# A change to a kernel

A Trainium2 kernel in raw Bass. Each change is traced through the code before it is run; then its result is given, and at the end why.

## The inputs

From the reference program:

~~~python
kernel_name = 'mk_macaron_d1_jaxref_r8_06abbe'
_drawn_inputs = setup_inputs
def setup_inputs(seed: int=0):
    np.random.seed(seed)
    _w = jnp.asarray
    def _L0_attn_setup():
        import jax, jax.numpy as jnp
        import numpy as np
        EMBED = 128
        HEADS = 16
        key = jax.random.key(seed)
        ks = jax.random.split(key, 6)
        N, S = (1, 512)
        half = EMBED // 2
        x = jax.random.normal(ks[0], (N, S, EMBED), dtype=jnp.float32)
        Wq = jax.random.normal(ks[1], (half, half), dtype=jnp.float32) * 0.02
        Wk = jax.random.normal(ks[2], (half, half), dtype=jnp.float32) * 0.02
        Wv = jax.random.normal(ks[3], (half, half), dtype=jnp.float32) * 0.02
        Wo = jax.random.normal(ks[4], (EMBED, half), dtype=jnp.float32) * 0.02
        bo = jnp.zeros((EMBED,), dtype=jnp.float32)
        return {'x': x, 'Wq': Wq, 'Wk': Wk, 'Wv': Wv, 'Wo': Wo, 'bo': bo}
    _L0_attn_in = _L0_attn_setup()
    def _L0_ffn_setup():
        import jax, jax.numpy as jnp
        import numpy as np
        E, TOP_K, D, H = (8, 2, 128, 256)
        B, S = (2, 256)
        key = jax.random.key(seed)
        ks = jax.random.split(key, 10)
        s = 0.02
        return {'x': jax.random.normal(ks[0], (B, S, D), dtype=jnp.float32), 'gate_w': jax.random.normal(ks[1], (E, D), dtype=jnp.float32) * s, 'gate_b': jnp.zeros((E,), dtype=jnp.float32), 'w0': jax.random.normal(ks[2], (E, H, D), dtype=jnp.float32) * s, 'b0': jnp.zeros((E, H), dtype=jnp.float32), 'w1': jax.random.normal(ks[3], (E, H, D), dtype=jnp.float32) * s, 'b1': jnp.zeros((E, H), dtype=jnp.float32), 'w2': jax.random.normal(ks[4], (E, D, H), dtype=jnp.float32) * s, 'b2': jnp.zeros((E, D), dtype=jnp.float32)}
    _L0_ffn_in = _L0_ffn_setup()
    _d = {'L0_attn_x': _L0_attn_in['x'], 'L0_attn_Wq': _L0_attn_in['Wq'], 'L0_attn_Wk': _L0_attn_in['Wk'], 'L0_attn_Wv': _L0_attn_in['Wv'], 'L0_attn_Wo': _L0_attn_in['Wo'], 'L0_attn_bo': _L0_attn_in['bo'], 'L0_ffn_gate_w': _L0_ffn_in['gate_w'], 'L0_ffn_gate_b': _L0_ffn_in['gate_b'], 'L0_ffn_w0': _L0_ffn_in['w0'], 'L0_ffn_b0': _L0_ffn_in['b0'], 'L0_ffn_w1': _L0_ffn_in['w1'], 'L0_ffn_b1': _L0_ffn_in['b1'], 'L0_ffn_w2': _L0_ffn_in['w2'], 'L0_ffn_b2': _L0_ffn_in['b2']}
    _x0 = _d['L0_attn_x']
    _d['L0_attn_x'] = jax.random.normal(jax.random.fold_in(jax.random.key(seed), 1), (16, 256, 128), dtype=_x0.dtype)
    del _x0
    return _d
def setup_inputs(seed=0):
    import zlib
    import numpy as np
    out = dict(_drawn_inputs(seed))
    spreads = {'L0_attn_bo': (0.0, 0.1),
     'L0_ffn_gate_b': (0.0, 0.1),
     'L0_ffn_b0': (0.0, 0.8),
     'L0_ffn_b1': (0.0, 0.8),
     'L0_ffn_b2': (0.0, 0.1)}
    factors = {'L0_attn_Wq': 8.0,
     'L0_attn_Wk': 8.0,
     'L0_attn_Wv': 8.0,
     'L0_attn_Wo': 8.0,
     'L0_ffn_w0': 8.0,
     'L0_ffn_w1': 8.0,
     'L0_ffn_w2': 7.903}
    for name, (base, spread) in spreads.items():
        noise = np.random.default_rng([zlib.crc32(name.encode()), seed]).standard_normal(out[name].shape)
        drawn = base * np.exp(spread * noise) if base else spread * noise
        out[name] = jnp.asarray(drawn.astype(out[name].dtype))
    for name, factor in factors.items():
        out[name] = (out[name] * factor).astype(out[name].dtype)
    return out
~~~

## The kernel

This version passes the check below. Parts that the changes do not touch are left out, as marked.

~~~python
from contextlib import ExitStack
import concourse.bass as bass
from concourse import mybir
ALU = mybir.AluOpType
ACT = mybir.ActivationFunctionType
AX = mybir.AxisListType
F32 = mybir.dt.float32
F32R = mybir.dt.float32r
BF16 = mybir.dt.bfloat16
U32 = mybir.dt.uint32
I32 = mybir.dt.int32
P = 128
NB, S = 16, 256
TOKENS = NB * S
TILES = TOKENS // P
E, HID = 8, 256
CH = HID // P
UNITS = E * CH
T = 512
TG = T // P
GROUPS = TOKENS // T
NH, DH, HALF = 16, 4, 64
EPS = 1e-5
SLOTS = 256
REGION = TOKENS + SLOTS
LISTED = (2 * TOKENS + E * (SLOTS - 1)) // SLOTS
SPARE = LISTED - 2 * TOKENS // SLOTS
ROWS = E * REGION + SPARE * SLOTS
# ... lines 29 to 35 stand in the diff
def macaron(nc, x, gate_wT, gate_b, w0T, b0T, w1T, b1T, w2T, b2, wqT, wkT, wvT, woT, bo, out):
# ... lines 37 to 44 stand in the diff
        xs = sb("x_tokens", [P, TILES, P])
        ident = sb("ident", [P, P])
        identb = sb("identb", [P, P], BF16)
        before = sb("before", [P, P], BF16)
        ones = sb("ones", [P, P], BF16)
        w_table = sb("w_table", [P, E, WCOLS], F32R)
        b_table = sb("b_table", [P, E, BCOLS])
        wqk_hi, wqk_lo = sb("wqk_hi", [P, P], F32R), sb("wqk_lo", [P, P], F32R)
        wv_hi, wv_lo = sb("wv_hi", [P, HALF], F32R), sb("wv_lo", [P, HALF], F32R)
        wo_hi, wo_lo = sb("wo_hi", [P, P], F32R), sb("wo_lo", [P, P], F32R)
# ... lines 55 to 70 stand in the diff
                  dict(w0=w0T, w1=w1T, w2=w2T, b2=b2, wq=wqT, wk=wkT, wv=wvT, wo=woT, bo=bo, gate_w=gate_wT,
# ... lines 72 to 78 stand in the diff
    def sb(n, shape, dt=F32):
        return c.enter_context(nc.sbuf_tensor(f"route_{n}", shape, dt))
    def sem(n):
# ... lines 82 to 88 stand in the diff
    diff, th = sb("diff", [P, TG]), sb("th", [P, TG])
    pick, prod = sb("pick", [P, GROUPS, 2, TG, E]), sb("prod", [P, 2, TG, E])
    hot = sb("hot", [P, TG, E], BF16)
    gained, run = sb("gained", [P, E]), sb("run", [P, 2, E], BF16)
    place = sb("place", [P, 2, TG])
    w12, rows = sb("w12", [P, 2, 2 * TILES]), sb("rows", [P, 2, 2 * TILES], U32)
    spare = sb("spare", [P, 2])
    over, blocks = sb("over", [P, E, LIMITS]), sb("blocks", [P, E])
# ... lines 97 to 101 left out
    y_at = sb("y_at", [P, 2, GROUPS, 2, TG], U32)
    listed, tail_row = sb("listed", [P, 2, 2], I32), sb("tail_row", [P, 2, E], I32)
    bn_done, stats_ready, vare_ready = sem("bn_done"), sem("stats_ready"), sem("vare_ready")
    rstd_done, xn_ready = sem("rstd_done"), sem("xn_ready")
    xT_ready, xhi_done, xsplit_ready = sem("xT_ready"), sem("xhi_done"), sem("xsplit_ready")
    logits_ready, pre_done, logits_done = sem("logits_ready"), sem("pre_done"), sem("logits_done")
    top_done, diff_ready, index_done, topf_done = sem("top_done"), sem("diff_ready"), sem("index_done"), sem("topf_done")
    tanh_ready, w12_done = sem("tanh_ready"), sem("w12_done")
    match_done, hot_ready, gained_done, run_ready = sem("match_done"), sem("hot_ready"), sem("gained_done"), sem("run_ready")
    pos_ready, prod_done, place_done, rows_ready = sem("pos_ready"), sem("prod_done"), sem("place_done"), sem("rows_ready")
# ... lines 112 to 122 stand in the diff
    def dve_stats(dve, g):
        wait(dve, rstd_done, g - 1)
        for t in range(TG):
            i = nc.vector.bn_stats(stats[:, t, :], xs[:, tile(g, t), :])
# ... lines 127 to 129 left out
        for t in range(TG):
            i = nc.vector.bn_aggr(mv[:, g % 2, t, :], stats[:, t, :])
        i.then_inc(stats_ready, 1)
        dve.wait_ge(stats_ready, g + 1)
        nc.vector.tensor_scalar(vare[:, g % 2], mv[:, g % 2, :, 1], EPS, None, ALU.add).then_inc(vare_ready, 1)
    def pool_rstd(pool, g):
        pool.wait_ge(vare_ready, g + 1)
        wait(pool, xn_ready, g - 1)
        nc.gpsimd.tensor_tensor(rstd[:, g % 2], vare[:, g % 2], const["neg_half"][:], ALU.pow).then_inc(rstd_done, 1)
    def dve_norm(dve, g):
        dve.wait_ge(rstd_done, g + 1)
# ... lines 141 to 154 stand in the diff
        wait(act, logits_ready, g)
        nc.scalar.activation(x_hi[:], ps[:, bank(g), :], ACT.Copy).then_inc(xhi_done, 1)
    def dve_lo(dve, g):
        dve.wait_ge(xhi_done, g + 1)
        nc.vector.tensor_tensor(x_lo[:], ps[:, bank(g), :], x_hi[:].bitcast(F32), ALU.subtract).then_inc(xsplit_ready, 1)
    def pe_logits(pe, g):
        pe.wait_ge(xsplit_ready, g + 1)
        for t in range(TG):
            o = ps[:, bank(g), t * 2 * E:(t + 1) * 2 * E]
            pe.matmul(o, x_hi[:, t * P:(t + 1) * P], const["gw_hl"][:], start=True, stop=False)
            mm = pe.matmul(o, x_lo[:, t * P:(t + 1) * P], const["gw_h0"][:], start=False, stop=True)
        mm.then_inc(logits_ready, 1)
    def dve_top(dve, g):
        dve.wait_ge(logits_ready, g + 1)
        two = ps[:, bank(g), 0:TG * 2 * E].rearrange("p (t n e) -> p t n e", n=2, e=E)
        nc.vector.tensor_tensor(pre[:], two[:, :, 1], const["gb"][:].unsqueeze(1).broadcast_to([P, TG, E]),
                                ALU.add).then_inc(pre_done, 1)
        dve.wait_ge(pre_done, g + 1)
        nc.vector.tensor_tensor(logits[:], two[:, :, 0], pre[:], ALU.add).then_inc(logits_done, 1)
# ... lines 174 to 185 left out
        nc.vector.tensor_copy(top_f[:], top_i[:, :, 0:2]).then_inc(topf_done, 1)
# ... lines 187 to 190 left out
    def dve_weights(dve, g):
        dve.wait_ge(tanh_ready, g + 1)
        cols = slice(g * TG, (g + 1) * TG)
        nc.vector.tensor_scalar(w12[:, 0, cols], th[:], 0.25, 0.25, ALU.mult, ALU.add)
# ... lines 195 to 200 stand in the diff
        dve.wait_ge(match_done, g + 1)
        wait(dve, pos_ready, g)
        nc.vector.tensor_tensor(hot[:], pick[:, g % GROUPS, 0], pick[:, g % GROUPS, 1], ALU.add).then_inc(hot_ready, 1)
        dve.wait_ge(hot_ready, g + 1)
        nc.vector.tensor_reduce(gained[:], hot[:].rearrange("p t e -> p e t"), AX.X, ALU.add).then_inc(gained_done, 1)
        dve.wait_ge(gained_done, g + 1)
        nc.vector.tensor_tensor(run[:, (g + 1) % 2], run[:, g % 2], gained[:], ALU.add).then_inc(run_ready, 1)
    def pe_positions(pe, g):
        pe.wait_ge(hot_ready, g + 1)
        pe.wait_ge(run_ready, g + g // GROUPS + 1)
        o = ps[:, bank(g), 64:64 + TG * E]
        if g % GROUPS == GROUPS - 1:
            pe.wait_ge(run_ready, g + g // GROUPS + 2)
            pe.matmul(ps[:, bank(g), 96:96 + E], const["ones"][:], run[:, GROUPS % 2], start=True, stop=True)
        pe.matmul(o, const["before"][:], hot[:].rearrange("p t e -> p (t e)"), start=True, stop=False)
        for t in range(TG - 1):
            pe.matmul(o[:, (t + 1) * E:], const["ones"][:], hot[:, t].unsqueeze(1).broadcast_to([P, TG - 1 - t, E]),
                      start=False, stop=False)
        mm = pe.matmul(o, const["ones"][:], run[:, g % 2].unsqueeze(1).broadcast_to([P, TG, E]), start=False, stop=True)
        mm.then_inc(pos_ready, 1)
    def dve_positions(dve, g):
        dve.wait_ge(pos_ready, g + 1)
        o = ps[:, bank(g), 64:64 + TG * E].rearrange("p (t e) -> p t e", e=E)
        nc.vector.tensor_tensor(prod[:], pick[:, g % GROUPS], o.unsqueeze(1).broadcast_to([P, 2, TG, E]), ALU.mult).then_inc(prod_done, 1)
        dve.wait_ge(prod_done, g + 1)
        nc.vector.tensor_reduce(place[:], prod[:], AX.X, ALU.add).then_inc(place_done, 1)
        dve.wait_ge(place_done, g + 1)
        nc.vector.scalar_tensor_tensor(out=rows[:, :, g * TG:(g + 1) * TG], in0=top_f[:].rearrange("p t r -> p r t"),
# ... lines 229 to 234 stand in the diff
                nc.gpsimd.indirect_dma_start(out=x_rows[:, :], out_offset=to, in_=xn[:, g % RX, t, :],
                                             in_offset=None).then_inc(sent[g % RX], 16)
    def all_sent(eng, turn):
        for i in range(RX):
            eng.wait_ge(sent[i], 16 * 2 * TG * len(range(i, GROUPS * (turn + 1), RX)))
    def dve_list(dve, turn):
        last = GROUPS * (turn + 1) - 1
        dve.wait_ge(pos_ready, last + 1)
        total, done = ps[:, bank(last), 96:96 + E], 11 * turn
        nc.vector.tensor_tensor(tail_row[:, turn], total, const["base"], ALU.add).then_inc(list_ready, 1)
        nc.vector.tensor_tensor(over[:], total.unsqueeze(2).broadcast_to([P, E, LIMITS]),
                                const["limit"].unsqueeze(1).broadcast_to([P, E, LIMITS]), ALU.is_gt).then_inc(list_step, 1)
        dve.wait_ge(list_step, done + 1)
        nc.vector.tensor_reduce(blocks[:], over[:], AX.X, ALU.add).then_inc(list_step, 1)
        dve.wait_ge(list_step, done + 2)
        nc.vector.tensor_tensor(summed[:], blocks[:].unsqueeze(1).broadcast_to([P, E, E]),
                                const["upto"].rearrange("p (a b) -> p a b", b=E), ALU.mult).then_inc(list_step, 1)
        nc.vector.tensor_scalar(skip[:], blocks[:], -float(SLOTS), float(REGION), ALU.mult, ALU.add).then_inc(list_step, 1)
# ... lines 253 to 261 left out
        nc.vector.tensor_scalar(listed[:, turn, 1:2], expert[:], float(E - 1), None, ALU.min).then_inc(list_ready, 1)
        dve.wait_ge(list_step, done + 9)
        nc.vector.tensor_tensor(listed[:, turn, 0:1], start[:], const["first_row"], ALU.add).then_inc(list_ready, 1)
        nc.vector.scalar_tensor_tensor(out=closed[:], in0=ends[:], scalar=-float(SLOTS), in1=const["base"],
                                       op0=ALU.mult, op1=ALU.add).then_inc(list_step, 1)
        dve.wait_ge(list_step, done + 10)
        nc.vector.scalar_tensor_tensor(out=gap[:], in0=blocks[:], scalar=float(SLOTS), in1=closed[:],
                                       op0=ALU.mult, op1=ALU.add).then_inc(list_step, 1)
    def dve_find(dve, turn):
        dve.wait_ge(list_step, 11 * (turn + 1))
        nc.vector.tensor_tensor(gaps[:], pick[:].rearrange("p g r t e -> p (g r t) e"),
                                gap[:].unsqueeze(1).broadcast_to([P, GROUPS * 2 * TG, E]), ALU.mult).then_inc(find_step, 1)
        dve.wait_ge(find_step, 2 * turn + 1)
        nc.vector.tensor_reduce(moved[:], gaps[:], AX.X, ALU.add).then_inc(find_step, 1)
        dve.wait_ge(find_step, 2 * turn + 2)
        own = rows[:, :, turn * TILES:(turn + 1) * TILES].rearrange("p r (g t) -> p g r t", t=TG)
        nc.vector.tensor_tensor(y_at[:, turn], own, moved[:].rearrange("p (g r t) -> p g r t", r=2, t=TG),
                                ALU.subtract).then_inc(found, 1)
# ... lines 280 to 298 stand in the diff
    yT_ready, rows_done = sem("yT_ready"), sem("rows_done")
    m = {}
# ... lines 301 to 307 stand in the diff
        sb("x_lo", [P, 2, SLOTS], F32R)
        sb("silu", [P, 2, CH, SLOTS])
        sb("act", [P, 2, CH, SLOTS])
        sb("act_hi", [P, AR, CH, SLOTS], F32R)
# ... lines 312 to 329 stand in the diff
            wait(pe, free, CH * (j - 1))
            for k in range(CH):
                o = ps[:, bank, k * SLOTS:(k + 1) * SLOTS]
                pe.matmul(o, w[:, w_hi + k * P:w_hi + (k + 1) * P], hi, start=True, stop=False)
                pe.matmul(o, w[:, w_hi + k * P:w_hi + (k + 1) * P], lo, start=False, stop=False)
                mm = pe.matmul(o, w[:, w_lo + k * P:w_lo + (k + 1) * P], hi, start=False, stop=True)
            mm.then_inc(ready, 1)
    def pe_second(pe, j):
        pe.wait_ge(hi_done, j + 1)
        wait(pe, y_copied, j)
        w, o = m["w"][:, j % WR], ps[:, Y, 0:SLOTS]
        for k in range(CH):
# ... lines 342 to 345 left out
        for k in range(CH):
            mm = pe.matmul(o, w[:, W2H + k * P:W2H + (k + 1) * P], m["act_lo"][:, j % AR, k], start=False, stop=(k == CH - 1))
        mm.then_inc(y_ready, 1)
    def pe_rows(pe, j):
        pe.wait_ge(y_copied, j + 1)
        wait(pe, rows_done, j)
        for i in range(2):
            mm = pe.transpose(ps[:, YT, i * P:(i + 1) * P], m["y"][:, j % 2, i * P:(i + 1) * P], const["ident"][:])
        mm.then_inc(yT_ready, 1)
    def pe(pe, turn):
        js, own = steps(turn, AHEAD, ROW_LAG)
# ... lines 357 to 365 left out
    def act_silu(act, j, k):
        act.wait_ge(h1_ready, j + 1)
        wait(act, act_done, CH * (j - 1))
        nc.scalar.activation(m["silu"][:, j % 2, k], ps[:, H1[j % 2], k * SLOTS:(k + 1) * SLOTS], ACT.Silu,
                             bias=m["b"][:, j % WR, B1 + k:B1 + k + 1]).then_inc(silu_done, 1)
    def act_xhi(act, j):
        act.wait_ge(xT_ready, j + 1)
        wait(act, h0_ready, j - 1)
        nc.scalar.activation(m["x_hi"][:, j % 2, :], ps[:, XT, 0:SLOTS], ACT.Copy).then_inc(xhi_done, 1)
    def act_hi(act, j):
        act.wait_ge(act_done, CH * (j + 1))
        wait(act, y_ready, j - AR + 1)
        nc.scalar.activation(m["act_hi"][:, j % AR].rearrange("p k t -> p (k t)"),
                             m["act"][:, j % 2].rearrange("p k t -> p (k t)"), ACT.Copy).then_inc(hi_done, 1)
    def act_y(act, j):
        act.wait_ge(y_ready, j + 1)
        wait(act, yT_ready, j - 1)
        nc.scalar.activation(m["y"][:, j % 2, :], ps[:, Y, 0:SLOTS], ACT.Identity,
# ... lines 384 to 390 stand in the diff
            if j + AHEAD in own:
                act_xhi(act, j + AHEAD)
            if j in own:
                act_hi(act, j)
            if j - Y_LAG in own:
                act_y(act, j - Y_LAG)
    def dve_act(dve, j, k):
        dve.wait_ge(h0_ready, j + 1)
        dve.wait_ge(silu_done, CH * j + k + 1)
        wait(dve, lo_done, j - 1)
        nc.vector.scalar_tensor_tensor(out=m["act"][:, j % 2, k], in0=ps[:, H0[j % 2], k * SLOTS:(k + 1) * SLOTS],
                                       scalar=m["b"][:, j % WR, B0 + k:B0 + k + 1], in1=m["silu"][:, j % 2, k],
                                       op0=ALU.add, op1=ALU.mult).then_inc(act_done, 1)
    def dve_xlo(dve, j):
        dve.wait_ge(xhi_done, j + 1)
        nc.vector.tensor_tensor(m["x_lo"][:, j % 2, :], ps[:, XT, 0:SLOTS], m["x_hi"][:, j % 2, :].bitcast(F32),
                                ALU.subtract).then_inc(xlo_done, 1)
    def dve_lo(dve, j):
        dve.wait_ge(hi_done, j + 1)
        wait(dve, y_ready, j - AR + 1)
        nc.vector.tensor_tensor(m["act_lo"][:, j % AR], m["act"][:, j % 2], m["act_hi"][:, j % AR].bitcast(F32),
# ... lines 412 to 422 stand in the diff
            if j + AHEAD in own:
# ... lines 424 to 464 stand in the diff
    HG = NH // NJ
    KP, KM = 24, 27
    SCALE = float(P // NH) ** -0.5
    UR = NH
    SBK, O, MISC_A, MISC_B = (3, 4), 5, 6, 7
    SA = (0, 1) * 8
    def sb(n, shape, dt=F32):
        return c.enter_context(nc.sbuf_tensor(f"attn_{n}", shape, dt))
    def sem(n):
        return c.enter_context(nc.semaphore(f"attn_{n}"))
    YG = 4
    qa, ka, va = [], [], []
    ones_rows = sb("ones_rows", [3, S], BF16)
    stats, mv = sb("stats", [P, 2, 6]), sb("mv", [P, 2, 2])
    vare, rstd = sb("vare", [P, 2]), sb("rstd", [P, 2])
    xn = sb("xn", [P, 2, 2, HALF])
# ... lines 481 to 489 left out
    xT_ready, xhi_done, xT_split = sem("xT_ready"), sem("xhi_done"), sem("xT_split")
# ... lines 491 to 499 left out
    y_ready, x_updated, bias_added = sem("y_ready"), sem("x_updated"), sem("bias_added")
    gathered, scaled = [sem(f"gathered{i}") for i in range(YG)], sem("scaled")
    summed, combined = sem("summed"), sem("combined")
    def first(v, n=1):
# ... lines 504 to 511 left out
    def misc_uses(s, bank):
        uses = []
        for name in ("project", "xT", "otok0") if bank == MISC_A else ("mT", "otok1", "oTs", "out"):
            b = s + BATCH[name]
            semaphore = dict(project=rem_done, xT=xT_split, otok0=norm_done, mT=mT_copied, otok1=norm_done,
# ... lines 517 to 520 left out
    def misc_free(eng, b, bank, name):
        s = b - BATCH[name]
        before = misc_uses(s - 1, bank)
        uses = before + misc_uses(s, bank)
        at = len(before) + [u[0] for u in misc_uses(s, bank)].index(name)
        if at:
            _, _, semaphore, value = uses[at - 1]
# ... lines 528 to 532 left out
    def pe_cols(pe, b, sl, h):
# ... lines 534 to 538 left out
        for kc in range(2):
            mm = pe.matmul(ps[:, SBK[h % 2], kc * S:(kc + 1) * S], ka[sl][:, h, kc * P:(kc + 1) * P],
# ... lines 541 to 592 left out
    MISC_OTOK = (MISC_A, MISC_B)
# ... lines 594 to 920 left out
        rows = kq_dram[b].rearrange("a i (d h) t -> (a i d) (h t)", d=DH)
# ... lines 922 to 975 left out
    def run():
        nonlocal yg, pt, nm, nmr, mp, mT, oT, rsum, otok, osp, oTs
        with ExitStack() as late:
            def sb(n, shape, dt=F32):
                return late.enter_context(nc.sbuf_tensor(f"attn_{n}", shape, dt))
# ... lines 981 to 1017 left out
            def _(dve):
# ... lines 1019 to 1021 left out
                route["dve_norm"](dve, LAST)
# ... lines 1023 to 1029 left out
            def _(sp):
                sp_before(sp)
                for s in range(NB + 3):
                    sp_step(sp, s, s % 4)
    return dict(run=run)
# ... lines 1035 to 1041 stand in the diff
            return late.enter_context(nc.sbuf_tensor(f"first_{name}", shape, dt))
        def sem(name):
            return c.enter_context(nc.semaphore(f"first_{name}"))
        staged = sb("staged", [P, 3, E * HID])
# ... lines 1046 to 1049 left out
        blocks["allocate"](late, 0)
# ... lines 1051 to 1053 left out
        const_made, ident_step, before_step, iota_made = sem("const_made"), sem("ident_step"), sem("before_step"), sem("iota_made")
        empty_made, gate_hi, gate_split, numbers_done = sem("empty_made"), sem("gate_hi"), sem("gate_split"), sem("numbers_done")
        copies_done, upto_done, zeros_made, zeros_out = sem("copies_done"), sem("upto_done"), sem("zeros_made"), sem("zeros_out")
        hi_done, lo_done, b_copied = sem("hi_done"), sem("lo_done"), sem("b_copied")
        parts = []
        for i in range(6):
            w, half = divmod(i, 2)
            es = slice(half * PIECE, (half + 1) * PIECE)
# ... lines 1062 to 1094 left out
        def _(act):
# ... lines 1096 to 1111 left out
            for i, at in ((0, B0), (1, B1)):
                nc.scalar.activation(b_table[:, :, at:at + CH], staged_b[:, i].rearrange("p (e k) -> p e k", k=CH),
                                     ACT.Copy).then_inc(b_copied, 1)
            blocks["act"](act, 0)
        @block.gpsimd
        def _(pool):
            nc.gpsimd.memset(ident[:], 0.0).then_inc(ident_step, 1)
            nc.gpsimd.memset(before_f[:], 1.0).then_inc(before_step, 1)
            pool.wait_ge(ident_step, 1)
            nc.gpsimd.affine_select(out=ident[:], in_=ident[:], compare_op=ALU.not_equal, fill=1.0, base=0,
                                    pattern=[[-1, P]], channel_multiplier=1).then_inc(ident_step, 1)
            pool.wait_ge(const_made, 2)
            route["pool_rstd"](pool, 0)
            pool.wait_ge(before_step, 1)
            nc.gpsimd.affine_select(out=before_f[:], in_=before_f[:], compare_op=ALU.is_gt, fill=0.0, base=0,
                                    pattern=[[1, P]], channel_multiplier=-1).then_inc(before_step, 1)
            for cols, pattern, step in ((slice(0, 8), [[1, E]], 0), (slice(8, 24), [[SLOTS, LIMITS]], 0),
# ... lines 1129 to 1134 stand in the diff
                if g + 2 < GROUPS:
                    route["pool_rstd"](pool, g + 2)
                route["pool_send"](pool, g, range(TG // 2, TG))
# ... lines 1138 to 1149 stand in the diff
            route["dve_stats"](dve, 0)
            route["dve_norm"](dve, 0)
            dve.wait_ge(gate_hi, 3)
            nc.vector.tensor_tensor(gw_hl[:, E:2 * E], staged_gw[:], gw_hl[:, 0:E].bitcast(F32),
                                    ALU.subtract).then_inc(gate_split, 1)
# ... lines 1155 to 1161 stand in the diff
            dve.wait_ge(const_made, 2)
            nc.vector.tensor_copy(const["ones"][:], ones_f[:]).then_inc(copies_done, 1)
            dve.wait_ge(ident_step, 2)
# ... lines 1165 to 1170 stand in the diff
                if g + 2 < GROUPS:
                    dve.wait_ge(x_loaded[g + 2], 16)
                    route["dve_stats"](dve, g + 2)
# ... lines 1174 to 1176 left out
                route["dve_positions"](dve, g)
                if g + 2 < GROUPS:
                    route["dve_norm"](dve, g + 2)
# ... lines 1180 to 1186 stand in the diff
            route["dve_find"](dve, 0)
            blocks["dve"](dve, 0)
        @block.sync
        def _(sp):
            for g in range(1, GROUPS):
                sp.dma_start(x_group(g), x_dram[:, 2 * g:2 * g + 2]).then_inc(x_loaded[g], 16)
            for i in range(6):
                w, half = divmod(i, 2)
                cols = slice(half * PIECE * HID, (half + 1) * PIECE * HID)
                sp.dma_start(staged[:, w, cols], dram[("w1", "w0", "w2")[w]][:, cols]).then_inc(w_loaded[i], 16)
            for i, name in enumerate(("b0", "b1")):
                sp.dma_start(staged_b[:, i], dram[name]).then_inc(b_loaded, 16)
            with nc.allow_non_contiguous_dma("one element a partition"):
                sp.dma_start(b_table[:, :, B2:B2 + 1], dram["b2"].rearrange("e (d o) -> d e o", o=1)).then_inc(b_loaded, 16)
            sp.dma_start(bo_sb[:], dram["bo"].partition_broadcast(P)).then_inc(attn_loaded, 16)
            for dst, name in ((wqk_f[0:HALF, 0:HALF], "wk"), (wqk_f[HALF:P, 0:HALF], "wk"),
                              (wqk_f[0:HALF, HALF:P], "wq"), (wqk_f[HALF:P, HALF:P], "wq"),
                              (wv_f[0:HALF, :], "wv"), (wv_f[HALF:P, :], "wv"),
# ... lines 1205 to 1221 stand in the diff
        blocks["allocate"](late, 1)
        block = late.enter_context(nc.Block())
        @block.tensor
        def _(pe):
            blocks["pe"](pe, 1)
        @block.scalar
        def _(act):
# ... lines 1229 to 1260 stand in the diff
            sp.wait_ge(stored, 16 * NB)
def kernel(L0_attn_x, L0_attn_Wq, L0_attn_Wk, L0_attn_Wv, L0_attn_Wo, L0_attn_bo, L0_ffn_gate_w,
           L0_ffn_gate_b, L0_ffn_w0, L0_ffn_b0, L0_ffn_w1, L0_ffn_b1, L0_ffn_w2, L0_ffn_b2):
# ... lines 1264 to 1269 left out
    def head_minor(w):
        return np32(w).reshape(NH, DH, HALF).transpose(1, 0, 2).reshape(HALF, HALF)
# ... lines 1272 to 1294 left out
~~~

## The check

Each version is built for the chip and then run in the instruction-level simulator with its race detector on. The run must end, and the outputs must be finite and agree with the reference within bounds. A version can fail by a data race, a semaphore race, a deadlock, NaN or inf, wrong values, a read of memory that it has not written, or a refusal by the build. The simulator fills memory that was never written with NaN and refuses most reads of bytes that still belong to an earlier tile. The race detector takes semaphore waits and drains, with what follows from them, as order. Queue order serves between TensorE's matmuls and transposes, except in the row-tile case below; on another engine it does not order a compute instruction's write after an earlier compute instruction's read, whatever the distance. It also counts as data races, when nothing orders them, two engines on one PSUM bank and 32-partition quadrant, reads included; two matmuls from different row tiles of one tiling mode into one bank and quadrant; and two Pool instructions in which different Q7 cores both read or both write the same 16 partitions, the cores being counted from each operand's start partition. A wait on an engine's compute instruction covers its earlier compute instructions. Most reads of SBUF or PSUM bytes last written under another tensor's name are refused, padding included.

## Change 1, to the kernel above

~~~diff
--- before.py
+++ after.py
@@ -29,7 +29,10 @@
 LIMITS = TOKENS // SLOTS
 W1H, W1L, W0H, W0L, W2H, W2L = (i * HID for i in range(6))
 WCOLS = 6 * HID
-B1, B0, B2, BCOLS = 0, CH, 2 * CH, 2 * CH + 1
+B1, B0, B2, BE, BCOLS = 0, CH, 2 * CH, 2 * CH + 1, 2 * CH + 2
+FIRST, TWICE, XCOLS = P, P + 1, P + 2
+NOBODY = 1.0e6
+DUMP = LISTED * SLOTS
 def wait(eng, sem, value):
     if value > 0:
         eng.wait_ge(sem, value)
@@ -37,8 +40,9 @@
     x_dram = x.rearrange("b (p j) d -> p b j d", j=2)
     out_dram = out.rearrange("b (p j) d -> p b j d", j=2)
     kq_dram = nc.dram_tensor("kq_pieces", [NB, 4, 2, HALF, S], BF16)
-    x_rows = nc.dram_tensor("x_rows", [ROWS, P], F32)
+    x_rows = nc.dram_tensor("x_rows", [ROWS, XCOLS], F32)
     y_rows = nc.dram_tensor("y_rows", [LISTED * SLOTS, P], F32)
+    y_tokens = nc.dram_tensor("y_tokens", [2 * TOKENS + DUMP, P], F32)
     with ExitStack() as ctx:
         def sb(name, shape, dt=F32):
             return ctx.enter_context(nc.sbuf_tensor(name, shape, dt))
@@ -55,16 +59,16 @@
         gw_hl, gw_h0 = sb("gate_w_hi_lo", [P, 2 * E], F32R), sb("gate_w_hi_0", [P, 2 * E], F32R)
         gb = sb("gate_b_sb", [P, E])
         bo_sb = sb("bo_sb", [P, P])
-        numbers_i = sb("numbers_i", [P, 98], I32)
-        numbers = sb("numbers", [P, 98])
-        zeros = sb("zeros", [P, 2 * P])
+        numbers_i = sb("numbers_i", [P, 132], I32)
+        numbers = sb("numbers", [P, 132])
+        no_rows = sb("no_rows", [P, 2, XCOLS])
         neg_half = sb("neg_half", [P, TG])
         ps = ctx.enter_context(nc.psum_tensor("ps", [P, 8, T], F32))
-        const = dict(ident=ident, before=before, ones=ones, gw_hl=gw_hl, gw_h0=gw_h0, gb=gb, neg_half=neg_half, zeros=zeros, iota=numbers[:, 0:E], limit=numbers[:, 8:8 + LIMITS],
+        const = dict(ident=ident, before=before, ones=ones, gw_hl=gw_hl, gw_h0=gw_h0, gb=gb, neg_half=neg_half, no_rows=no_rows, iota=numbers[:, 0:E], limit=numbers[:, 8:8 + LIMITS],
                      base=numbers[:, 24:24 + E], upto=numbers[:, 32:96], block=numbers[:, 96:97],
-                     first_row=numbers[:, 97:98])
+                     first_row=numbers[:, 97:98], twice=numbers[:, 98:98 + TILES], dumped=numbers[:, 130:132])
         route = router(nc, ctx, xs, const, ps, x_rows)
-        blocks = experts(nc, ctx, route, const, w_table, b_table, ps, x_rows, y_rows)
+        blocks = experts(nc, ctx, route, const, w_table, b_table, ps, x_rows, y_rows, y_tokens)
         attn = attention(nc, ctx, xs, ident, identb, wqk_hi, wqk_lo, wv_hi, wv_lo, wo_hi, wo_lo, bo_sb,
                          neg_half, kq_dram, ps, route, blocks, y_rows)
         first_ffn(nc, ctx, xs, x_dram, const, numbers_i, numbers, identb, w_table, b_table,
@@ -72,7 +76,7 @@
                        gate_b=gate_b, b0=b0T, b1=b1T),
                   (wqk_hi, wqk_lo, wv_hi, wv_lo, wo_hi, wo_lo, bo_sb), x_rows, kq_dram, route, blocks)
         attn["run"]()
-        second_ffn(nc, ctx, xs, out_dram, y_rows, route, blocks)
+        second_ffn(nc, ctx, xs, out_dram, y_tokens, route, blocks)
 def router(nc, c, xs, const, ps, x_rows):
     BANKS = ((6, 7), (2,))
     RX = 4
@@ -82,7 +86,7 @@
         return c.enter_context(nc.semaphore(f"route_{n}"))
     stats, mv = sb("stats", [P, TG, 6]), sb("mv", [P, 2, TG, 2])
     vare, rstd = sb("vare", [P, 2, TG]), sb("rstd", [P, 2, TG])
-    xn = sb("xn", [P, RX, TG, P])
+    xn = sb("xn", [P, RX, TG, XCOLS])
     x_hi, x_lo = sb("x_hi", [P, T], F32R), sb("x_lo", [P, T], F32R)
     pre, logits, top = sb("pre", [P, TG, E]), sb("logits", [P, TG, E]), sb("top", [P, TG, E])
     top_i, top_f = sb("top_i", [P, TG, E], U32), sb("top_f", [P, TG, 2])
@@ -112,11 +116,14 @@
     sent = [sem(f"sent{i}") for i in range(RX)]
     list_step, list_ready = sem("list_step"), sem("list_ready")
     find_step, found = sem("find_step"), sem("found")
+    marked, marks_blank = sem("marked"), sem("marks_blank")
     def bank(g):
         banks = BANKS[g // GROUPS]
         return banks[g % len(banks)]
     def tile(g, t):
         return g % GROUPS * TG + t
+    def blank(eng):
+        eng.memset(xn[:, :, :, FIRST:XCOLS], 0.0).then_inc(marks_blank, 1)
     def begin(dve, turn):
         wait(dve, pos_ready, GROUPS * turn)
         nc.vector.memset(run[:, 0, :], 0.0).then_inc(run_ready, 1)
@@ -141,14 +148,14 @@
         wait(dve, xT_ready, g - RX + 1)
         wait(dve, sent[g % RX], 16 * 2 * TG * (g // RX))
         for t in range(TG):
-            i = nc.vector.tensor_scalar(xn[:, g % RX, t, :], xs[:, tile(g, t), :], mv[:, g % 2, t, 0:1],
+            i = nc.vector.tensor_scalar(xn[:, g % RX, t, 0:P], xs[:, tile(g, t), :], mv[:, g % 2, t, 0:1],
                                         rstd[:, g % 2, t:t + 1], ALU.subtract, ALU.mult)
         i.then_inc(xn_ready, 1)
     def pe_transpose(pe, g):
         pe.wait_ge(xn_ready, g + 1)
         wait(pe, prod_done, g - len(BANKS[g // GROUPS]) + 1)
         for t in range(TG):
-            mm = pe.transpose(ps[:, bank(g), t * P:(t + 1) * P], xn[:, g % RX, t, :], const["ident"][:])
+            mm = pe.transpose(ps[:, bank(g), t * P:(t + 1) * P], xn[:, g % RX, t, 0:P], const["ident"][:])
         mm.then_inc(xT_ready, 1)
     def act_hi(act, g):
         act.wait_ge(xT_ready, g + 1)
@@ -195,6 +202,11 @@
         nc.vector.tensor_scalar(w12[:, 1, cols], th[:], -0.25, 0.25, ALU.mult, ALU.add).then_inc(w12_done, 1)
     def dve_pick(dve, g):
         dve.wait_ge(topf_done, g + 1)
+        if g >= GROUPS:
+            marks = xn[:, g % RX, :, FIRST:XCOLS]
+            first = g % GROUPS * TG
+            nc.vector.tensor_copy(marks[:, :, 0:1], top_f[:, :, 0:1]).then_inc(marked, 1)
+            nc.vector.tensor_copy(marks[:, :, 1:2], const["twice"][:, first:first + TG].unsqueeze(2)).then_inc(marked, 1)
         choice = top_f[:].rearrange("p t r -> p r t").unsqueeze(3).broadcast_to([P, 2, TG, E])
         nc.vector.tensor_tensor(pick[:, g % GROUPS], const["iota"].unsqueeze(1).unsqueeze(1).broadcast_to([P, 2, TG, E]), choice,
                                 ALU.is_equal).then_inc(match_done, 1)
@@ -229,6 +241,9 @@
                                        scalar=float(REGION), in1=place[:], op0=ALU.mult, op1=ALU.add).then_inc(rows_ready, 1)
     def pool_send(pool, g, ts=range(TG)):
         pool.wait_ge(rows_ready, g + 1)
+        if g < RX:
+            pool.wait_ge(marks_blank, 1)
+        wait(pool, marked, 2 * (g - GROUPS + 1))
         for t in ts:
             for r in range(2):
                 to = bass.IndirectOffsetOnAxis(ap=rows[:, r, g * TG + t:g * TG + t + 1], axis=0)
@@ -280,19 +295,24 @@
     def y_offset(turn, tile, r):
         g, t = divmod(tile, TG)
         return bass.IndirectOffsetOnAxis(ap=y_at[:, turn, g, r, t:t + 1], axis=0)
-    return dict(begin=begin, pool_rstd=pool_rstd, dve_stats=dve_stats, dve_norm=dve_norm, pe_transpose=pe_transpose,
+    return dict(begin=begin, blank=blank, pool_rstd=pool_rstd, dve_stats=dve_stats, dve_norm=dve_norm, pe_transpose=pe_transpose,
                 act_hi=act_hi, dve_lo=dve_lo, pe_logits=pe_logits, dve_top=dve_top, act_tanh=act_tanh,
                 dve_weights=dve_weights, dve_pick=dve_pick, pe_positions=pe_positions, dve_positions=dve_positions,
                 pool_send=pool_send, dve_list=dve_list, dve_find=dve_find, found=found, y_offset=y_offset, all_sent=all_sent, list_ready=list_ready, listed=listed,
                 tail_row=tail_row, w12=w12)
-def experts(nc, c, route, const, w_table, b_table, ps, x_rows, y_rows):
+def experts(nc, c, route, const, w_table, b_table, ps, x_rows, y_rows, y_tokens):
     XR, WR, AR, YR = 4, 4, 3, 3
+    IR = 6
+    W_AHEAD, AT_ONCE = 2, 13
     H1, H0, XT, Y, YT = (0, 1), (2, 3), 4, 5, 6
     AHEAD, Y_LAG, ROW_LAG = 2, 2, 3
     def sem(n):
         return c.enter_context(nc.semaphore(f"experts_{n}"))
     tails = sem("tails")
     x_in, y_out = [sem(f"x_in{i}") for i in range(XR)], [sem(f"y_out{i}") for i in range(YR)]
+    y_sent = [sem(f"y_sent{i}") for i in range(YR)]
+    w0_ready, w2_ready, to_ready = sem("w0_ready"), sem("w2_ready"), sem("to_ready")
+    row_found = sem("row_found")
     w_ready, xT_ready, xhi_done, xlo_done = sem("w_ready"), sem("xT_ready"), sem("xhi_done"), sem("xlo_done")
     h1_ready, h0_ready, silu_done, act_done = sem("h1_ready"), sem("h0_ready"), sem("silu_done"), sem("act_done")
     hi_done, lo_done, y_ready, y_copied = sem("hi_done"), sem("lo_done"), sem("y_ready"), sem("y_copied")
@@ -301,7 +321,7 @@
     def allocate(late, turn):
         def sb(n, shape, dt=F32):
             m[n] = late.enter_context(nc.sbuf_tensor(f"experts{turn}_{n}", shape, dt))
-        sb("x", [P, XR, 2, P])
+        sb("x", [P, XR, 2, XCOLS])
         sb("w", [P, WR, WCOLS], F32R)
         sb("b", [P, WR, BCOLS])
         sb("x_hi", [P, 2, SLOTS], F32R)
@@ -312,18 +332,28 @@
         sb("act_lo", [P, AR, CH, SLOTS], F32R)
         sb("y", [P, 2, SLOTS])
         sb("y_tokens", [P, YR, 2, P])
+        if turn:
+            sb("row", [P, 2, 2])
+            m["to"] = late.enter_context(nc.sbuf_tensor("experts1_to", [P, IR, 2], U32))
     def steps(turn, before, after):
         own = range(turn * LISTED, (turn + 1) * LISTED)
         return range(own.start - before, own.stop + after), own
+    def wait_out(eng, j):
+        first = len(range(j % YR, LISTED, YR))
+        uses = j // YR + 1
+        wait(eng, y_out[j % YR], 16 * min(uses, first))
+        wait(eng, y_sent[j % YR], 32 * (uses - first))
     def pe_x(pe, j):
         pe.wait_ge(x_in[j % XR], 16 * (j // XR + 1))
         wait(pe, xlo_done, j)
         for i in range(2):
-            mm = pe.transpose(ps[:, XT, i * P:(i + 1) * P], m["x"][:, j % XR, i, :], const["ident"][:])
+            mm = pe.transpose(ps[:, XT, i * P:(i + 1) * P], m["x"][:, j % XR, i, 0:P], const["ident"][:])
         mm.then_inc(xT_ready, 1)
     def pe_first(pe, j):
         pe.wait_ge(xlo_done, j + 1)
         pe.wait_ge(w_ready, 2 * (j + 1))
+        wait(pe, w0_ready, j - LISTED + 1)
+        wait(pe, w2_ready, j - LISTED + 1)
         w, hi, lo = m["w"][:, j % WR], m["x_hi"][:, j % 2, :], m["x_lo"][:, j % 2, :]
         for bank, w_hi, w_lo, ready, free in ((H1[j % 2], W1H, W1L, h1_ready, silu_done),
                                               (H0[j % 2], W0H, W0L, h0_ready, act_done)):
@@ -384,7 +414,15 @@
                              bias=m["b"][:, j % WR, B2:B2 + 1]).then_inc(y_copied, 1)
     def act(act, turn):
         js, own = steps(turn, AHEAD, Y_LAG)
+        if turn:
+            act.wait_ge(route["list_ready"], 6)
+        es = {}
         for j in js:
+            n = j + W_AHEAD
+            if turn and n in own:
+                if n not in es:
+                    es = {i: expert_of(act, i) for i in own[n - own.start:n - own.start + AT_ONCE]}
+                act_w2(act, n, es[n])
             if j in own:
                 for k in range(CH):
                     act_silu(act, j, k)
@@ -412,11 +450,29 @@
                                 ALU.subtract).then_inc(lo_done, 1)
     def dve_rows(dve, j):
         dve.wait_ge(yT_ready, j + 1)
-        wait(dve, y_out[j % YR], 16 * (j // YR))
+        wait_out(dve, j - YR)
         nc.vector.tensor_copy(m["y_tokens"][:, j % YR], ps[:, YT, 0:SLOTS].rearrange("p (i d) -> p i d", d=P)).then_inc(rows_done, 1)
+    def dve_to(dve, j):
+        dve.wait_ge(x_in[j % XR], 16 * (j // XR + 1))
+        dve.wait_ge(w_ready, 2 * (j + 1))
+        wait_out(dve, j - IR)
+        marks = m["x"][:, j % XR, :, FIRST:XCOLS]
+        wait(dve, to_ready, j - LISTED - 1)
+        nc.vector.scalar_tensor_tensor(out=m["row"][:, j % 2].unsqueeze(2), in0=marks[:, :, 0:1],
+                                       scalar=m["b"][:, j % WR, BE:BE + 1], in1=marks[:, :, 1:2],
+                                       op0=ALU.not_equal, op1=ALU.add).then_inc(row_found, 1)
+        dve.wait_ge(row_found, j - LISTED + 1)
+        nc.vector.scalar_tensor_tensor(out=m["to"][:, j % IR, :], in0=const["dumped"], scalar=float((j - LISTED) * SLOTS),
+                                       in1=m["row"][:, j % 2], op0=ALU.add, op1=ALU.min).then_inc(to_ready, 1)
     def dve(dve, turn):
         js, own = steps(turn, AHEAD, ROW_LAG)
+        es = {}
         for j in js:
+            n = j + W_AHEAD
+            if turn and n in own:
+                if n not in es:
+                    es = {i: expert_of(dve, i) for i in own[n - own.start:n - own.start + AT_ONCE]}
+                dve_w0(dve, n, es[n])
             if j in own:
                 for k in range(CH):
                     dve_act(dve, j, k)
@@ -424,41 +480,82 @@
                 dve_xlo(dve, j + AHEAD)
             if j - ROW_LAG in own:
                 dve_rows(dve, j - ROW_LAG)
+            if turn and j in own:
+                dve_to(dve, j)
             if j in own:
                 dve_lo(dve, j)
-    def pool(pool, turn):
-        pool.wait_ge(route["list_ready"], 3 * (turn + 1))
-        js, own = steps(turn, 0, 0)
-        for j in js:
-            i = j - own.start
-            e = pool.value_load(route["listed"][i:i + 1, turn, 1:2], min_val=0, max_val=E - 1)
+    def pool_weights(pool):
+        pool.wait_ge(route["list_ready"], 3)
+        for j in range(LISTED):
+            e = pool.value_load(route["listed"][j:j + 1, 0, 1:2], min_val=0, max_val=E - 1)
             wait(pool, y_copied, j - WR + 1)
             nc.gpsimd.tensor_copy(m["w"][:, j % WR], w_table[:, bass.ds(e, 1), :].rearrange("p a w -> p (a w)")).then_inc(w_ready, 1)
             nc.gpsimd.tensor_copy(m["b"][:, j % WR], b_table[:, bass.ds(e, 1), :].rearrange("p a w -> p (a w)")).then_inc(w_ready, 1)
-    def sp(sp, turn):
+    def expert_of(eng, j):
+        return eng.value_load(route["listed"][j - LISTED:j - LISTED + 1, 1, 1:2], min_val=0, max_val=E - 1)
+    def part(j, e, at):
+        cols = slice(at, at + 2 * HID)
+        return m["w"][:, j % WR, cols], w_table[:, bass.ds(e, 1), cols].rearrange("p a w -> p (a w)")
+    def pool_w1(pool, j):
+        e = expert_of(pool, j)
+        wait(pool, y_copied, j - WR + 1)
+        wait(pool, to_ready, j - WR - LISTED + 1)
+        nc.gpsimd.tensor_copy(*part(j, e, W1H)).then_inc(w_ready, 1)
+        nc.gpsimd.tensor_copy(m["b"][:, j % WR], b_table[:, bass.ds(e, 1), :].rearrange("p a w -> p (a w)")).then_inc(w_ready, 1)
+    def act_w2(act, j, e):
+        wait(act, y_ready, j - WR + 1)
+        nc.scalar.activation(*part(j, e, W2H), ACT.Copy).then_inc(w2_ready, 1)
+    def dve_w0(dve, j, e):
+        wait(dve, h0_ready, j - WR + 1)
+        nc.vector.tensor_copy(*part(j, e, W0H)).then_inc(w0_ready, 1)
+    def pool_scatter(pool):
+        pool.wait_ge(route["list_ready"], 6)
+        for j in range(LISTED, LISTED + WR - 1):
+            pool_w1(pool, j)
+        for j in range(LISTED, 2 * LISTED):
+            if j + WR - 1 < 2 * LISTED:
+                pool_w1(pool, j + WR - 1)
+            pool.wait_ge(rows_done, j + 1)
+            pool.wait_ge(to_ready, j - LISTED + 1)
+            for i in range(2):
+                to = bass.IndirectOffsetOnAxis(ap=m["to"][:, j % IR, i:i + 1], axis=0)
+                nc.gpsimd.indirect_dma_start(out=y_tokens[:, :], out_offset=to, in_=m["y_tokens"][:, j % YR, i, :],
+                                             in_offset=None).then_inc(y_sent[j % YR], 16)
+    def sp_list(sp, turn):
         sp.wait_ge(route["list_ready"], 3 * turn + 1)
         for e in range(E):
             at = sp.value_load(route["tail_row"][0:1, turn, e:e + 1], min_val=0, max_val=e * REGION + TOKENS)
-            sp.dma_start(x_rows[bass.ds(at, SLOTS), :].rearrange("(p i) d -> p (i d)", i=2), const["zeros"][:]).then_inc(tails, 16)
+            sp.dma_start(x_rows[bass.ds(at, SLOTS), :].rearrange("(p i) d -> p i d", i=2), const["no_rows"][:]).then_inc(tails, 16)
         sp.wait_ge(route["list_ready"], 3 * (turn + 1))
         route["all_sent"](sp, turn)
         sp.wait_ge(tails, 16 * E * (turn + 1))
-        js, own = steps(turn, XR, ROW_LAG)
+    def sp_x(sp, j):
+        turn, i = divmod(j, LISTED)
+        at = sp.value_load(route["listed"][i:i + 1, turn, 0:1], min_val=0, max_val=ROWS - SLOTS)
+        wait(sp, xT_ready, j - XR + 1)
+        wait(sp, to_ready, j - XR - LISTED + 1)
+        sp.dma_start(m["x"][:, j % XR], x_rows[bass.ds(at, SLOTS), :].rearrange("(p i) d -> p i d", i=2)).then_inc(x_in[j % XR], 16)
+    def sp_first(sp):
+        sp_list(sp, 0)
+        js, own = steps(0, XR, ROW_LAG)
         for j in js:
-            n = j + XR
-            if n in own:
-                at = sp.value_load(route["listed"][n - own.start:n - own.start + 1, turn, 0:1], min_val=0, max_val=ROWS - SLOTS)
-                wait(sp, xT_ready, n - XR + 1)
-                sp.dma_start(m["x"][:, n % XR], x_rows[bass.ds(at, SLOTS), :].rearrange("(p i) d -> p i d", i=2)).then_inc(x_in[n % XR], 16)
+            if j + XR in own:
+                sp_x(sp, j + XR)
             n = j - ROW_LAG
             if n in own:
                 sp.wait_ge(rows_done, n + 1)
-                i = n - own.start
-                sp.dma_start(y_rows[i * SLOTS:(i + 1) * SLOTS, :].rearrange("(p i) d -> p i d", i=2), m["y_tokens"][:, n % YR]).then_inc(y_out[n % YR], 16)
+                sp.dma_start(y_rows[n * SLOTS:(n + 1) * SLOTS, :].rearrange("(p i) d -> p i d", i=2), m["y_tokens"][:, n % YR]).then_inc(y_out[n % YR], 16)
+    def sp_second(sp):
+        sp_list(sp, 1)
+        js, own = steps(1, XR, 0)
+        for j in js:
+            if j + XR in own:
+                sp_x(sp, j + XR)
     def all_out(eng, turn):
-        for i in range(YR):
-            eng.wait_ge(y_out[i], 16 * len(range(i, LISTED * (turn + 1), YR)))
-    return dict(allocate=allocate, pe=pe, act=act, dve=dve, pool=pool, sp=sp, all_out=all_out)
+        for j in range(LISTED * (turn + 1) - YR, LISTED * (turn + 1)):
+            wait_out(eng, j)
+    return dict(allocate=allocate, pe=pe, act=act, dve=dve, pool_weights=pool_weights, pool_scatter=pool_scatter,
+                sp_first=sp_first, sp_second=sp_second, all_out=all_out)
 def attention(nc, c, xs, ident, identb, wqk_hi, wqk_lo, wv_hi, wv_lo, wo_hi, wo_lo, bo_sb,
               neg_half, kq_dram, ps, route, blocks, y_rows):
     NJ = 4
@@ -1035,7 +1132,7 @@
 def first_ffn(nc, c, xs, x_dram, const, numbers_i, numbers, identb, w_table, b_table, dram, attn_weights, x_rows,
               kq_dram, route, blocks):
     wqk_hi, wqk_lo, wv_hi, wv_lo, wo_hi, wo_lo, bo_sb = attn_weights
-    ident, gw_hl, gw_h0, zeros = const["ident"], const["gw_hl"], const["gw_h0"], const["zeros"]
+    ident, gw_hl, gw_h0, no_rows = const["ident"], const["gw_hl"], const["gw_h0"], const["no_rows"]
     PIECE = E // 2
     with ExitStack() as late:
         def sb(name, shape, dt=F32):
@@ -1129,6 +1226,8 @@
                                         (slice(24, 32), [[REGION, E]], 0), (slice(32, 96), [[1, E], [-1, E]], 0),
                                         (slice(96, 97), [[0, 1]], 1), (slice(97, 98), [[0, 1]], SLOTS)):
                 nc.gpsimd.iota(numbers_i[:, cols], pattern=pattern, base=0, channel_multiplier=step).then_inc(iota_made, 1)
+            nc.gpsimd.iota(numbers_i[:, 98:98 + TILES], pattern=[[2 * S, NB], [2, 2]], base=0, channel_multiplier=4).then_inc(iota_made, 1)
+            nc.gpsimd.iota(numbers_i[:, 130:132], pattern=[[1, 2]], base=2 * TOKENS, channel_multiplier=2).then_inc(iota_made, 1)
             route["pool_rstd"](pool, 1)
             for g in range(GROUPS):
                 route["pool_send"](pool, g, range(TG // 2))
@@ -1138,12 +1237,14 @@
             pool.wait_ge(lo_done, len(parts))
             pool.wait_ge(b_copied, 2)
             pool.wait_ge(b_loaded, 48)
-            blocks["pool"](pool, 0)
+            pool.wait_ge(upto_done, 3)
+            blocks["pool_weights"](pool)
         @block.vector
         def _(dve):
             nc.vector.memset(const["neg_half"][:], -0.5).then_inc(const_made, 1)
             nc.vector.memset(empty[:], 0.0).then_inc(empty_made, 1)
-            nc.vector.memset(zeros[:], 0.0).then_inc(zeros_made, 1)
+            nc.vector.memset(no_rows[:], 0.0).then_inc(zeros_made, 1)
+            route["blank"](dve)
             nc.vector.memset(ones_f[:], 1.0).then_inc(const_made, 1)
             dve.wait_ge(x_loaded[0], 16)
             route["begin"](dve, 0)
@@ -1155,7 +1256,7 @@
             dve.wait_ge(x_loaded[1], 16)
             route["dve_stats"](dve, 1)
             route["dve_lo"](dve, 0)
-            dve.wait_ge(iota_made, 6)
+            dve.wait_ge(iota_made, 8)
             nc.vector.tensor_copy(numbers[:], numbers_i[:]).then_inc(numbers_done, 1)
             dve.wait_ge(before_step, 2)
             nc.vector.tensor_copy(const["before"][:], before_f[:]).then_inc(copies_done, 1)
@@ -1165,6 +1266,9 @@
             nc.vector.tensor_copy(identb[:], ident[:]).then_inc(copies_done, 1)
             dve.wait_ge(numbers_done, 1)
             nc.vector.tensor_scalar(const["upto"], const["upto"], 0.0, None, ALU.is_ge).then_inc(upto_done, 1)
+            dve.wait_ge(zeros_out, 16 * NB)
+            nc.vector.memset(no_rows[:, :, TWICE:XCOLS], NOBODY).then_inc(upto_done, 1)
+            nc.vector.tensor_copy(b_table[:, :, BE:BE + 1], const["iota"].unsqueeze(2)).then_inc(upto_done, 1)
             route["dve_norm"](dve, 1)
             for g in range(GROUPS):
                 route["dve_top"](dve, g)
@@ -1180,7 +1284,7 @@
                 route["dve_weights"](dve, g)
                 for i in split(g) if 0 < g < GROUPS - 1 else ():
                     dve_split(dve, i)
-            dve.wait_ge(upto_done, 1)
+            dve.wait_ge(upto_done, 3)
             route["dve_list"](dve, 0)
             for i in split(GROUPS - 1):
                 dve_split(dve, i)
@@ -1205,17 +1309,18 @@
                               (wo_f[0:HALF, :], "wo"), (wo_f[HALF:P, :], "wo")):
                 sp.dma_start(dst, dram[name]).then_inc(attn_loaded, 16)
             sp.wait_ge(zeros_made, 1)
-            sp.dma_start(x_rows[E * REGION:ROWS, :].rearrange("(s p i) d -> p s (i d)", p=P, i=2),
-                         zeros[:].unsqueeze(1).broadcast_to([P, SPARE, 2 * P])).then_inc(zeros_out, 16)
             for b in range(NB):
                 sp.dma_start(kq_dram[b, 3, 0, 0:3 * NH].rearrange("(n i) t -> n (i t)", i=2),
-                             zeros[0:3 * NH // 2, :].bitcast(BF16)).then_inc(zeros_out, 16)
+                             no_rows[0:3 * NH // 2].rearrange("p i d -> p (i d)")[:, 0:2 * P].bitcast(BF16)).then_inc(zeros_out, 16)
+            sp.wait_ge(upto_done, 3)
+            sp.dma_start(x_rows[E * REGION:ROWS, :].rearrange("(s p i) d -> p s (i d)", p=P, i=2),
+                         no_rows[:].rearrange("p i d -> p (i d)").unsqueeze(1).broadcast_to([P, SPARE, 2 * XCOLS])).then_inc(zeros_out, 16)
             sp.wait_ge(zeros_out, 16 * (NB + 1))
-            blocks["sp"](sp, 0)
-def second_ffn(nc, c, xs, out_dram, y_rows, route, blocks):
+            blocks["sp_first"](sp)
+def second_ffn(nc, c, xs, out_dram, y_tokens, route, blocks):
     with ExitStack() as late:
-        y = late.enter_context(nc.sbuf_tensor("second_y", [P, TILES, 2, P], F32))
-        gathered = [c.enter_context(nc.semaphore(f"second_gathered{g}")) for g in range(GROUPS)]
+        y = late.enter_context(nc.sbuf_tensor("second_y", [P, NB, 2, 2, P], F32))
+        y_in = [c.enter_context(nc.semaphore(f"second_y_in{i}")) for i in range(4)]
         half_done = c.enter_context(nc.semaphore("second_half_done"))
         x_done = c.enter_context(nc.semaphore("second_x_done"))
         stored = c.enter_context(nc.semaphore("second_stored"))
@@ -1229,32 +1334,28 @@
             blocks["act"](act, 1)
         @block.gpsimd
         def _(pool):
-            blocks["pool"](pool, 1)
-            blocks["all_out"](pool, 1)
-            pool.wait_ge(route["found"], 2)
-            for b in range(NB):
-                for t in range(2):
-                    for r in range(2):
-                        tile = 2 * b + t
-                        nc.gpsimd.indirect_dma_start(out=y[:, tile, r, :], out_offset=None, in_=y_rows[:, :],
-                                                     in_offset=route["y_offset"](1, tile, r)).then_inc(gathered[b // 2], 16)
+            blocks["pool_scatter"](pool)
         @block.vector
         def _(dve):
-            route["dve_find"](dve, 1)
             blocks["dve"](dve, 1)
             for b in range(NB):
-                dve.wait_ge(gathered[b // 2], 16 * 8)
+                dve.wait_ge(y_in[b // 4], 16 * 4)
                 for r, done in ((0, half_done), (1, x_done)):
-                    for tile in (2 * b, 2 * b + 1):
-                        i = nc.vector.scalar_tensor_tensor(out=xs[:, tile, :], in0=y[:, tile, r, :],
-                                                           scalar=route["w12"][:, r, TILES + tile:TILES + tile + 1], in1=xs[:, tile, :],
-                                                           op0=ALU.mult, op1=ALU.add)
+                    for t in range(2):
+                        tile = 2 * b + t
+                        i = nc.vector.scalar_tensor_tensor(out=xs[:, tile, :], in0=y[:, b, t, r, :],
+                                                           scalar=route["w12"][:, r, TILES + tile:TILES + tile + 1],
+                                                           in1=xs[:, tile, :], op0=ALU.mult, op1=ALU.add)
                     i.then_inc(done, 1)
                     if r == 0:
                         dve.wait_ge(half_done, b + 1)
         @block.sync
         def _(sp):
-            blocks["sp"](sp, 1)
+            blocks["sp_second"](sp)
+            blocks["all_out"](sp, 1)
+            for b in range(NB):
+                rows = y_tokens[b * 2 * S:(b + 1) * 2 * S, :].rearrange("(p i) d -> p (i d)", i=4)
+                sp.dma_start(y[:, b].rearrange("p t r d -> p (t r d)"), rows).then_inc(y_in[b // 4], 16)
             for b in range(NB):
                 sp.wait_ge(x_done, b + 1)
                 sp.dma_start(out_dram[:, b], xs[:, 2 * b:2 * b + 2, :]).then_inc(stored, 16)
~~~

### Trace

1. Hunks in order.
 - Constants: BE=5, BCOLS=6, FIRST=128, TWICE=129, XCOLS=130, DUMP=39*256=9984.
 - DRAM: x_rows becomes 130 wide; y_tokens is [18176,128].
 - numbers grows to 132 columns; zeros becomes no_rows [P,2,130].
 - Router: xn is 130 wide; `blank`, `marked` and `marks_blank` are new; dve_pick writes marks when g>=8; pool_send has two new waits.
 - Experts: y_sent, w0_ready, w2_ready, to_ready and row_found are new; wait_out, dve_to, act_w2, dve_w0, pool_w1 and pool_scatter are new; sp is split in two.
 - first_ffn: two more iotas, the BE column, a NOBODY memset, and the spare-row DMA moved later.
 - second_ffn: the gather becomes a linear load of y_tokens; dve_find(1) is gone.

2. Numbers. LISTED=39, SPARE=7. The loop's six iota tuples plus two make 8, matching `dve.wait_ge(iota_made, 8)`. Columns 98:130 and 130:132 fill numbers exactly. `twice` is 512b+2t+4p, which is 2*(256b+2p+t), at most 8190. `dumped` is 8192+2p+i; with (j-39)*256 added, at most 8192+9728+255=18175, the last row of y_tokens.

3. Is the no_rows switch ordered? Zeros are written and zeros_made raised; SP issues 16 kq DMAs from 24 partitions, flattened to 260 columns and cut to 256, all zero at that time. DVE waits `zeros_out, 16 * NB`, then sets NOBODY. The 17th zeros_out DMA is issued only after upto_done 3, which lies past the DVE wait, so it cannot help meet 256. SP reaches zeros_made without any wait on DVE work, so there is no cycle. Tails and spare rows then carry FIRST=0, TWICE=1e6.

4. BE column: it is written from iota after numbers_done. The DMA and ACT write columns 4 and 0..3 of b_table, so the bytes are disjoint. Pool reads after `pool.wait_ge(upto_done, 3)`.

5. Marks. Turn 0 needs written bytes: the DVE memset covers all four slots, and pool_send g=0..3 waits marks_blank; later groups follow on Pool's queue. For g=8, slot 0 was sent by groups 0 and 4, 8 DMAs each: 256. dve_norm(8) waits 16*8*2=256 before the marks are rewritten. g=15, slot 3: 16*8*3=384, groups 3, 7, 11. Pool waits marked 2 at g=8 and 16 at g=15, matching two increments a group. The marks copy reads top_f; the later match_done wait covers that read before any rewrite.

6. Does each row reach the right place? Row = (FIRST != e) + TWICE, so the first choice gives 2*token and the second 2*token+1. The load takes rows 4p..4p+3 of batch b to `y[:, b, t, r]` with i=2t+r, which agrees. Empty rows exceed 1e6 and `min` sends them to a dump row of their own. Indices within one scatter are unique, as the Trainium skill's DMA page requires. Rows past an expert's total, up to 256, are overwritten by no_rows, so stale turn-0 rows are not scattered. Every row 0..8191 is written once.

7. wait_out. first=13 for each slot. j=-3: uses 0, no wait. j=36: y_out 208. j=39: uses 14, y_out 208 and y_sent 32, two DMAs of 16. j=77: y_sent 416. SP's all_out covers 75, 76, 77, hence all scatters, before y_tokens is read. In turn 0, all_out waits 208 on each of the three.

8. dve_to. x marks: waits x_in; SP reuse waits to_ready for step n-4 (n=43: value 1). b: pool_w1 waits the same. Row slot: `wait(dve, to_ready, j - LISTED - 1)` gives 1 at j=41, which is step 39. The second instruction waits row_found j-38. `to` slot: wait_out(j-6), at j=45 step 39's scatter. Operand shapes are [P,2,1] and [P,2]; all are in SBUF and the scalar is [P,1].

9. Weight parts: columns 0:512 by Pool, 512:1024 by DVE, 1024:1536 by ACT, together 1536. PE waits w_ready 80, w0_ready 1 and w2_ready 1 at j=39. Reuse at j=43: Pool waits y_copied 40, ACT y_ready 40, DVE h0_ready 40, each covering step 39's reads. F32R copies of already rounded values do not change them.

10. expert_of on ACT waits list_ready 6. DVE does not; is `listed` complete for it? In dve_list both writes precede the instruction that raises list_step 10, and `dve.wait_ge(list_step, done + 10)` covers the earlier ones. 39 splits into three runs of 13, so at n=52 and 65 es is rebuilt. Thirteen live registers an engine is the builder's limit to accept; nothing printed shows it.

11. Deadlock? ACT iteration j waits y of step j-2 before silu(j). That needs hi(j-2), lo(j-2) and y(j-3) copied, all from earlier iterations. DVE's w0(j+2) needs h0 of step j-2. Pool: w1(j+3), then rows_done of step j. So w1(j+4) follows rows of step j, and PE's first(j+4) must not stand ahead of pe_rows(j). DVE takes rows(j) at iteration j+3, and act(j+3) there needs only w1(j+3), already issued. PE's own order is in lines 357 to 365, left out. With first(i) at PE iteration i this runs; with first(i+1) ahead of rows(i-3) it would lock. This cannot be closed from the print.

12. The removed dve_find(1) and `found` 2 wait go together with the gather; turn 0 keeps its own. y_in gets four DMAs per semaphore: 64, as waited. `second_y` keeps its 32 KiB. The buffers shown add only a few hundred bytes per partition, and the net semaphore growth is five; neither total can be formed.

13. Weighing: data, marks, counts and reuse close everywhere in print. The riskiest new access is the reuse of `m["to"]` and `m["y_tokens"]` under in-flight scatters, closed by `wait_out(dve, j - IR)` and `wait_out(dve, j - YR)`. The residual risks are the PE interleaving against Pool's three-step lead, and after it a build limit on registers. The forecast is a pass.

Verdict before the run: it passes the check (chance of passing: 70 in 100).

### Result

The version passed the check. It also gave the right result on a Trainium2 chip.

## Why change 1 passed

A near version failed with a data race:

~~~text
RaceCondition: Single-core race (core 0)
WRITE(experts1_row) without proper synchronization with prior op READ(experts1_row) which is DVE instruction #1448, but this WRITE is only synchronized with DVE instructions through #1447.
Prior Instruction I-16191 : DVE TensorScalarPtr wait:S[experts_row_found]>=1 out=[dt.uint32@experts1_to_set+6:[[12, 128], [1, 2]]] in=[dt.float32@numbers_set+130:[[132, 128], [1, 2]], 0, dt.float32@experts1_row_set:[[2, 128], [1, 2]]] op0=AluOpType.add reverse0=False op1=AluOpType.min reverse1=False apply_transpose=False is_tensor_scalar_addr=False is_scalar_tensor_tensor=True is_tensor_tensor_scan=False negate_second_output=False  update:S[experts_to_ready]++1
[cut]
~~~

From that version to this one:

~~~diff
--- before.py
+++ after.py
@@ -334,5 +334,5 @@
         sb("y_tokens", [P, YR, 2, P])
         if turn:
-            sb("row", [P, 2])
+            sb("row", [P, 2, 2])
             m["to"] = late.enter_context(nc.sbuf_tensor("experts1_to", [P, IR, 2], U32))
     def steps(turn, before, after):
@@ -458,10 +458,11 @@
         wait_out(dve, j - IR)
         marks = m["x"][:, j % XR, :, FIRST:XCOLS]
-        nc.vector.scalar_tensor_tensor(out=m["row"][:].unsqueeze(2), in0=marks[:, :, 0:1],
+        wait(dve, to_ready, j - LISTED - 1)
+        nc.vector.scalar_tensor_tensor(out=m["row"][:, j % 2].unsqueeze(2), in0=marks[:, :, 0:1],
                                        scalar=m["b"][:, j % WR, BE:BE + 1], in1=marks[:, :, 1:2],
                                        op0=ALU.not_equal, op1=ALU.add).then_inc(row_found, 1)
         dve.wait_ge(row_found, j - LISTED + 1)
         nc.vector.scalar_tensor_tensor(out=m["to"][:, j % IR, :], in0=const["dumped"], scalar=float((j - LISTED) * SLOTS),
-                                       in1=m["row"][:], op0=ALU.add, op1=ALU.min).then_inc(to_ready, 1)
+                                       in1=m["row"][:, j % 2], op0=ALU.add, op1=ALU.min).then_inc(to_ready, 1)
     def dve(dve, turn):
         js, own = steps(turn, AHEAD, ROW_LAG)
~~~

The easiest place to break is the small buffer `m["row"]`. In each `dve_to`, one Vector instruction writes it and the next reads it, so a later step's write must be ordered after an earlier step's read.

The rule comes from the task's check: on an engine other than TensorE, queue order does not order a compute instruction's write after an earlier compute instruction's read, so a semaphore wait or an explicit drain must.

In the near version `row` was one slot, `sb("row", [P, 2])`, and its write had no wait on `to_ready`. The message shows this. The prior read I-16191 waits `experts_row_found` at 1, so it is step 39's `min`. It is DVE instruction #1448, and the write is ordered only through #1447. The write is likely step 40's, and #1447 likely the step-39 write that `row_found` covers.

Here `sb("row", [P, 2, 2])` gives two slots. Step 39 uses slot 1, step 40 slot 0 and step 41 slot 1 again. `wait(dve, to_ready, j - LISTED - 1)` asks for 1 at j=41, the increment carried by step 39's read. At j=77 it asks for 37, which is step 75's read, again the same slot.

The trace in hindsight. The forecast was right. Step 8 decided it: it matched the `row` slot's wait, 1 at j=41, to step 39.

Step 6 has a small slip: "Empty rows exceed 1e6". For expert 0 the mark 0 equals e, so the row is exactly 1.0e6. `min` still picks the dump row.

Step 11 rested on PE lines left out, and step 10 left thirteen live registers to the builder. The pass settles both for this version, as well as the space and semaphore totals that step 12 could not form.

Step 13 named the `to` and `y_tokens` slots as riskiest; the near run failed at `row` instead.

To carry over. When one Vector instruction writes a small scratch buffer and the next reads it in every step, look for a wait on the reader or on a later compute instruction of its engine, or an explicit drain, before the slot is written again, and count it against the number of slots.
